# A change to a kernel

A Trainium2 kernel in Tile for eight cores. Each change is traced through the code before it is run; then its result is given, and at the end why.

## The reference

~~~python
import numpy as np
import jax
import jax.numpy as jnp
def _softmax(x, axis=-1):
    return jax.nn.softmax(x, axis=axis)
def _gelu(x):
    return jax.nn.gelu(x, approximate=True)
def _silu(x):
    return jax.nn.silu(x)
def _sigmoid(x):
    return jax.nn.sigmoid(x)
def _layernorm(x, axis=-1, eps=1e-05):
    m = jnp.mean(x, axis=axis, keepdims=True)
    v = jnp.var(x, axis=axis, keepdims=True)
    return (x - m) / jnp.sqrt(v + eps)
def _scatter_add(tgt, idx, src, axis=0):
    return tgt.at[idx].add(src)
def _segment_sum(src, seg, n):
    return jax.ops.segment_sum(src, seg, n)
kernel_name = 'mk_seq_preln_d1_jaxref_r8_d3fe8d'
def setup_float32(seed: int=0):
    np.random.seed(seed)
    _w = jnp.asarray
    def _L0_attn_setup():
        import jax, jax.numpy as jnp
        import numpy as np
        H = 8
        LN_EPS = 1e-05
        key = jax.random.key(0)
        ks = jax.random.split(key, 4)
        B, S, D = (4, 256, 128)
        x = jax.random.normal(ks[0], (B, S, D), dtype=jnp.float32)
        sc = 1.0 / np.sqrt(D)
        Wq = jax.random.normal(ks[1], (D, D), dtype=jnp.float32) * sc
        Wk = jax.random.normal(ks[2], (D, D), dtype=jnp.float32) * sc
        Wv = jax.random.normal(ks[3], (D, D * H), dtype=jnp.float32) * sc
        return {'x': x, 'Wq': Wq, 'bq': jnp.zeros((D,), jnp.float32), 'Wk': Wk, 'bk': jnp.zeros((D,), jnp.float32), 'Wv': Wv, 'bv': jnp.zeros((D * H,), jnp.float32), 'gamma': jnp.ones((D,), jnp.float32), 'beta': jnp.zeros((D,), jnp.float32)}
    _L0_attn_in = _L0_attn_setup()
    def _L0_ffn_setup():
        import jax, jax.numpy as jnp
        import numpy as np
        NUM_EXPERTS = 8
        TOP_K = 2
        D_MODEL = 128
        D_HID = 512
        BATCH, SEQ = (2, 256)
        key = jax.random.key(0)
        ks = jax.random.split(key, 5)
        s = 0.02
        return {'x': jax.random.normal(ks[0], (BATCH, SEQ, D_MODEL), dtype=jnp.float32), 'Wg': jax.random.normal(ks[1], (D_MODEL, NUM_EXPERTS), dtype=jnp.float32) * s, 'bg': jnp.zeros((NUM_EXPERTS,), dtype=jnp.float32), 'W0': jax.random.normal(ks[2], (NUM_EXPERTS, D_MODEL, D_HID), dtype=jnp.float32) * s, 'b0': jnp.zeros((NUM_EXPERTS, D_HID), dtype=jnp.float32), 'W1': jax.random.normal(ks[3], (NUM_EXPERTS, D_MODEL, D_HID), dtype=jnp.float32) * s, 'b1': jnp.zeros((NUM_EXPERTS, D_HID), dtype=jnp.float32), 'W2': jax.random.normal(ks[4], (NUM_EXPERTS, D_HID, D_MODEL), dtype=jnp.float32) * s, 'b2': jnp.zeros((NUM_EXPERTS, D_MODEL), dtype=jnp.float32)}
    _L0_ffn_in = _L0_ffn_setup()
    _d = {'L0_attn_x': _L0_attn_in['x'], 'L0_attn_Wq': _L0_attn_in['Wq'], 'L0_attn_bq': _L0_attn_in['bq'], 'L0_attn_Wk': _L0_attn_in['Wk'], 'L0_attn_bk': _L0_attn_in['bk'], 'L0_attn_Wv': _L0_attn_in['Wv'], 'L0_attn_bv': _L0_attn_in['bv'], 'L0_attn_gamma': _L0_attn_in['gamma'], 'L0_attn_beta': _L0_attn_in['beta'], 'L0_ffn_Wg': _L0_ffn_in['Wg'], 'L0_ffn_bg': _L0_ffn_in['bg'], 'L0_ffn_W0': _L0_ffn_in['W0'], 'L0_ffn_b0': _L0_ffn_in['b0'], 'L0_ffn_W1': _L0_ffn_in['W1'], 'L0_ffn_b1': _L0_ffn_in['b1'], 'L0_ffn_W2': _L0_ffn_in['W2'], 'L0_ffn_b2': _L0_ffn_in['b2']}
    _x0 = _d['L0_attn_x']
    _d['L0_attn_x'] = jax.random.normal(jax.random.fold_in(jax.random.key(0), 1), (2, 2048, 128), dtype=_x0.dtype)
    del _x0
    return _d
def reference_float32(L0_attn_x, L0_attn_Wq, L0_attn_bq, L0_attn_Wk, L0_attn_bk, L0_attn_Wv, L0_attn_bv, L0_attn_gamma, L0_attn_beta, L0_ffn_Wg, L0_ffn_bg, L0_ffn_W0, L0_ffn_b0, L0_ffn_W1, L0_ffn_b1, L0_ffn_W2, L0_ffn_b2):
    def _L0_attn_ref(x, Wq, bq, Wk, bk, Wv, bv, gamma, beta):
        import jax, jax.numpy as jnp
        import numpy as np
        H = 8
        LN_EPS = 1e-05
        B, S, D = x.shape
        dk = D // H
        mu = jnp.mean(x, axis=-1, keepdims=True)
        var = jnp.mean(jnp.square(x - mu), axis=-1, keepdims=True)
        xn = (x - mu) * jax.lax.rsqrt(var + LN_EPS) * gamma + beta
        q = (xn @ Wq + bq).reshape(B, S, H, dk).transpose(0, 2, 1, 3)
        k = (xn @ Wk + bk).reshape(B, S, H, dk).transpose(0, 2, 1, 3)
        v = (xn @ Wv + bv).reshape(B, S, H, D).transpose(0, 2, 1, 3)
        scores = jnp.einsum('bhsd,bhtd->bhst', q, k) / jnp.sqrt(jnp.asarray(dk, x.dtype))
        p = jax.nn.softmax(scores, axis=-1)
        att = jnp.einsum('bhst,bhtd->bhsd', p, v)
        out = att.reshape(S, B, D, H).sum(axis=-1).reshape(B, S, D)
        return out
    def _L0_ffn_ref(x, Wg, bg, W0, b0, W1, b1, W2, b2):
        import jax, jax.numpy as jnp
        import numpy as np
        NUM_EXPERTS = 8
        TOP_K = 2
        D_MODEL = 128
        D_HID = 512
        BATCH, SEQ = (2, 256)
        n, s, d = x.shape
        gate_logits = x @ Wg + bg
        top_vals, top_idx = jax.lax.top_k(gate_logits, TOP_K)
        w = jax.nn.softmax(top_vals, axis=-1)
        combine = jnp.sum(jax.nn.one_hot(top_idx, NUM_EXPERTS, dtype=x.dtype) * w[..., None], axis=-2)
        xf = x.reshape(n * s, d)
        h = jnp.einsum('td,edh->eth', xf, W0) + b0[:, None, :]
        g = jax.nn.silu(jnp.einsum('td,edh->eth', xf, W1) + b1[:, None, :])
        y = jnp.einsum('eth,ehd->etd', h * g, W2) + b2[:, None, :]
        out = jnp.einsum('te,etd->td', combine.reshape(n * s, NUM_EXPERTS), y)
        return out.reshape(n, s, d)
    x = L0_attn_x
    x = x + _L0_attn_ref(_layernorm(x, axis=-1), L0_attn_Wq, L0_attn_bq, L0_attn_Wk, L0_attn_bk, L0_attn_Wv, L0_attn_bv, L0_attn_gamma, L0_attn_beta)
    x = x + _L0_ffn_ref(_layernorm(x, axis=-1), L0_ffn_Wg, L0_ffn_bg, L0_ffn_W0, L0_ffn_b0, L0_ffn_W1, L0_ffn_b1, L0_ffn_W2, L0_ffn_b2)
    return x
_drawn_inputs = setup_float32
def setup_float32(seed=0):
    import zlib
    import numpy as np
    out = dict(_drawn_inputs(seed))
    spreads = {'L0_attn_bq': (0.0, 0.1),
     'L0_attn_bk': (0.0, 2.0),
     'L0_attn_bv': (0.0, 0.1),
     'L0_attn_gamma': (1.0, 0.2),
     'L0_attn_beta': (0.0, 0.1),
     'L0_ffn_bg': (0.0, 0.1),
     'L0_ffn_b0': (0.0, 0.8),
     'L0_ffn_b1': (0.0, 0.8),
     'L0_ffn_b2': (0.0, 0.493)}
    factors = {'L0_ffn_W0': 6.904, 'L0_ffn_W1': 6.964, 'L0_ffn_W2': 6.312}
    for name, (base, spread) in spreads.items():
        noise = np.random.default_rng([zlib.crc32(name.encode()), seed]).standard_normal(out[name].shape)
        drawn = base * np.exp(spread * noise) if base else spread * noise
        out[name] = jnp.asarray(drawn.astype(out[name].dtype))
    for name, factor in factors.items():
        out[name] = (out[name] * factor).astype(out[name].dtype)
    return out
def setup_inputs():
    return {k: jnp.asarray(v).astype(jnp.bfloat16) for k, v in setup_float32(0).items()}
def reference(**inputs):
    out = reference_float32(**{k: v.astype(jnp.float32) for k, v in inputs.items()})
    return jax.tree.map(lambda v: v.astype(jnp.bfloat16), out)
~~~

## The kernel

This version passes the check below.

~~~python
import numpy as np
import concourse.bass as bass
import concourse.tile as tile
from concourse import mybir
from concourse.masks import make_identity
F32 = mybir.dt.float32
BF16 = mybir.dt.bfloat16
F16 = mybir.dt.float16
U32 = mybir.dt.uint32
AF = mybir.ActivationFunctionType
OP = mybir.AluOpType
AX = mybir.AxisListType
EPS = 1e-5
SHIFT = 7.0
def input_shard_spec():
    hp = ("core_b", "hbm")
    return {
        "L0_attn_x": ("core_a", None, None),
        "L0_attn_Wq": (None, hp),
        "L0_attn_bq": (hp,),
        "L0_attn_Wk": (None, hp),
        "L0_attn_bk": (hp,),
        "L0_attn_Wv": (None, hp),
        "L0_attn_bv": (hp,),
    }
def kernel(tc, ins, outs):
    nc = tc.nc
    x = ins["L0_attn_x"]
    out = outs[0]
    pe, dve, act, pool, sp = nc.tensor, nc.vector, nc.scalar, nc.gpsimd, nc.sync
    import contextlib
    with contextlib.ExitStack() as st:
        cst = st.enter_context(tc.sbuf_pool(name="cst", bufs=1))
        wrk = st.enter_context(tc.sbuf_pool(name="wrk", bufs=2))
        slw = st.enter_context(tc.sbuf_pool(name="slw", bufs=1))
        ppool = st.enter_context(tc.sbuf_pool(name="pp", bufs=8))
        psS = st.enter_context(tc.psum_pool(name="psS", bufs=2))
        psP = st.enter_context(tc.psum_pool(name="psP", bufs=1))
        xt = cst.tile([128, 16, 128], BF16, name="xt")
        xsrc = x[0].rearrange("(p n) d -> p n d", n=16)
        wk = cst.tile([128, 32], BF16, name="wk")
        wq = cst.tile([128, 32], BF16, name="wq")
        wv = cst.tile([128, 256], BF16, name="wv")
        gba = cst.tile([128, 1], BF16, name="gba")
        gbb = cst.tile([128, 1], BF16, name="gbb")
        bqr = cst.tile([1, 32], BF16, name="bqr")
        bvr = cst.tile([8, 32], BF16, name="bvr")
        xr = cst.tile([128, 2, 2, 128], BF16, name="xr")
        sp.dma_start(out=xt[:, 0:4, :], in_=xsrc[:, 0:4, :])
        sp.dma_start(out=gba[:], in_=ins["L0_attn_gamma"][:].rearrange("(p o) -> p o", o=1))
        act.dma_start(out=wq[:], in_=ins["L0_attn_Wq"][:, :])
        act.dma_start(out=wk[:], in_=ins["L0_attn_Wk"][:, :])
        sp.dma_start(out=xt[:, 4:8, :], in_=xsrc[:, 4:8, :])
        sp.dma_start(out=gbb[:], in_=ins["L0_attn_beta"][:].rearrange("(p o) -> p o", o=1))
        sp.dma_start(out=bqr[:], in_=ins["L0_attn_bq"][:].rearrange("(o c) -> o c", o=1))
        sp.dma_start(out=wv[:], in_=ins["L0_attn_Wv"][:, :])
        sp.dma_start(out=xt[:, 8:12, :], in_=xsrc[:, 8:12, :])
        sp.dma_start(out=xt[:, 12:16, :], in_=xsrc[:, 12:16, :])
        sp.dma_start(out=bvr[:], in_=ins["L0_attn_bv"][:].rearrange("(c k) -> k c", k=8))
        pid = sp.partition_id()
        xrows = x[0][bass.ds((pid % 4) * 512, 512), :]
        w1s = cst.tile([128, 8, 512], BF16, name="w1s")
        w0s = cst.tile([128, 8, 512], BF16, name="w0s")
        w2s = cst.tile([128, 8, 4, 128], BF16, name="w2s")
        w1b = cst.tile([128, 8, 512], BF16, name="w1b")
        w0b = cst.tile([128, 8, 512], BF16, name="w0b")
        W0, W1, W2 = ins["L0_ffn_W0"], ins["L0_ffn_W1"], ins["L0_ffn_W2"]
        wg = cst.tile([128, 8], BF16, name="wg")
        wgb = cst.tile([128, 8], BF16, name="wgb")
        b2 = cst.tile([8, 128], BF16, name="b2")
        for k in range(2):
            es = slice(4 * k, 4 * k + 4)
            for ws, wb, W in ((w1s, w1b, W1), (w0s, w0b, W0)):
                sp.dma_start(out=ws[0:127, es], in_=W[es, 0:127, :].rearrange("e d h -> d e h"))
                sp.dma_start(out=wb[0:127, es], in_=W[es, 127:128, :].rearrange("e o h -> o e h").broadcast_to([127, 4, 512]))
            if k == 0:
                sp.dma_start(out=w1s[127:128, :, :], in_=ins["L0_ffn_b1"][:, :].unsqueeze(0))
                sp.dma_start(out=w0s[127:128, :, :], in_=ins["L0_ffn_b0"][:, :].unsqueeze(0))
                sp.dma_start(out=xr[:], in_=xrows.rearrange("(h p u) d -> p h u d", h=2, u=2))
                sp.dma_start(out=wg[0:127], in_=ins["L0_ffn_Wg"][0:127, :])
                dve.memset(wgb[:], 0.0)
                sp.dma_start(out=wgb[0:127], in_=ins["L0_ffn_Wg"][127:128, :].broadcast_to([127, 8]))
                sp.dma_start(out=wg[127:128], in_=ins["L0_ffn_bg"][:].unsqueeze(0))
                sp.dma_start(out=b2[:], in_=ins["L0_ffn_b2"][:, :])
        for k in range(2):
            es = slice(4 * k, 4 * k + 4)
            sp.dma_start(out=w2s[:, es], in_=W2[es, :, :].rearrange("e (j p) d -> p e j d", p=128))
        scr = cst.tile([128, 1], F32, name="scr")
        zz = cst.tile([128, 512], BF16, name="zz")
        idb = cst.tile([128, 128], BF16, name="idb")
        idf = cst.tile([128, 128], F32, name="idf")
        amat = cst.tile([128, 128], F32, name="amat")
        gw = cst.tile([128, 128], F32, name="gw")
        wvf = cst.tile([128, 32], F32, name="wvf")
        gv = cst.tile([128, 32], F32, name="gv")
        ones1 = cst.tile([8, 128], BF16, name="ones1")
        oneb = cst.tile([1, 1], BF16, name="oneb")
        mhalf = cst.tile([128, 8], F32, name="mhalf")
        ebase = cst.tile([128, 1], F32, name="ebase")
        mone = cst.tile([128, 1], F32, name="mone")
        vall = cst.tile([128, 16, 2, 17], F16, name="vall")
        sgn = cst.tile([128, 2], F32, name="sgn")
        iota = cst.tile([128, 8], F32, name="iota")
        res01 = cst.tile([128, 2, 128], BF16, name="res01")
        res2 = cst.tile([128, 128], BF16, name="res2")
        res3 = cst.tile([128, 128], BF16, name="res3")
        res = [res01[:, 0], res01[:, 1], res2[:], res3[:]]
        okt = [cst.tile([128, 8], BF16, name=f"okt{k}") for k in range(2)]
        gd1 = cst.tile([128, 8], BF16, name="gd1")
        gd2 = cst.tile([128, 8], BF16, name="gd2")
        onec = cst.tile([128, 1], BF16, name="onec")
        idh = cst.tile([128, 128], F16, name="idh")
        kT = cst.tile([128, 2048], BF16, name="kT")
        qT = [cst.tile([128, 2048], BF16, name=f"qT{h}") for h in range(2)]
        xff = [cst.tile([128, 128], F32, name=f"xff{u}") for u in range(4)]
        ET = mybir.EngineType
        st.enter_context(tc.manual_schedule(engines={ET.PE, ET.Activation, ET.DVE, ET.Pool, ET.SP}))
        dve.memset(idb[:], 0.0)
        pool.affine_select(out=idb[:], in_=idb[:], compare_op=OP.not_equal, fill=1.0, base=0, pattern=[[-1, 128]], channel_multiplier=1)
        dve.memset(scr[:], 1.0)
        act.activation(scr[:], scr[:], AF.Exp)
        dve.memset(zz[:], 0.0)
        def warm(n, tag):
            wm = psP.tile([128, 512], F32, name="wm", tag=tag)
            for _ in range(n):
                pe.matmul(wm[:], zz[:, 0:128], zz[:], start=True, stop=True)
        warm(2, "y")
        warm(2, "h")
        dve.memset(gw[:, 32:96], 0.0)
        dve.tensor_copy(idf[:], idb[:])
        dve.tensor_scalar(amat[:], idf[:], 1.0 / 128.0, None, OP.subtract)
        KPAD = float(np.array([0x3F803F80], dtype=np.uint32).view(np.float32)[0])
        assert -4.0 * SHIFT / 32.0 == -0.875
        QPAD = float(np.array([0xBF60BF60], dtype=np.uint32).view(np.float32)[0])
        def pad(t, c0, c1, v):
            pool.memset(t[96:128, c0 * 512 : c1 * 512].bitcast(F32), v)
        pad(kT, 0, 1, KPAD)
        pad(qT[0], 0, 1, QPAD)
        pool.memset(oneb[:], 1.0)
        pool.memset(mhalf[:], -0.5)
        pool.memset(vall[:], 1.0)
        pool.memset(mone[:], -1.0)
        pool.memset(ones1[:], 1.0)
        pool.memset(ebase[:], 2.718281828459045)
        pad(qT[0], 1, 2, QPAD)
        pad(kT, 1, 4, KPAD)
        for e in range(8):
            pool.memset(iota[:, e : e + 1], float(e))
        for k in range(2):
            pool.memset(sgn[:, k : k + 1], k - 0.5)
        for u in range(4):
            pool.memset(xff[u][:, 127:128], 1.0)
        for u in range(2):
            pool.memset(okt[u][:], 1.0)
        pool.memset(onec[:], 1.0)
        gbf = cst.tile([128, 2], F32, name="gbf")
        wh = cst.tile([128, 3, 96], BF16, name="wh")
        wvh = cst.tile([128, 32], BF16, name="wvh")
        wvl = cst.tile([128, 32], BF16, name="wvl")
        wr3 = cst.tile([128, 2, 96], BF16, name="wr3")
        bq3 = cst.tile([1, 2, 96], BF16, name="bq3")
        wl = cst.tile([128, 3, 96], BF16, name="wl")
        qb = cst.tile([128, 2], F32, name="qb")
        bvb = cst.tile([128, 32], F32, name="bvb")
        xrb = cst.tile([128, 2, 2, 128], F32, name="xrb")
        xT = cst.tile([128, 2048], BF16, name="xT")
        Rb = cst.tile([96, 2048], F32, name="Rb")
        stt_ = cst.tile([128, 16, 6], F32, name="bnst")
        mv = cst.tile([128, 16, 2], F32, name="mv")
        vv = cst.tile([128, 16], F32, name="vv")
        rr = cst.tile([128, 16], F32, name="rr")
        wps = {}
        def prep_w0():
            dve.tensor_copy(gbf[:, 0:1], gba[:])
        def prep_w1():
            dve.tensor_scalar(gw[:, 0:32], wk[:], gbf[:, 0:1], None, OP.mult)
            dve.tensor_scalar(gw[:, 32:128].rearrange("p (h c) -> p h c", c=48)[:, :, 0:16], wq[:].rearrange("p (h c) -> p h c", h=2), gbf[:, 0:1], None, OP.mult)
            wps["k"] = psP.tile([128, 128], F32, name="wps", tag="pv")
            pe.matmul(wps["k"][:, 0:96], amat[:], gw[:, 0:96], start=True, stop=True)
            rep = wps["k"][:, 0:96].rearrange("p (a c) -> p a c", a=3).unsqueeze(2).broadcast_to([128, 3, 3, 32])
            act.copy(wh[:].rearrange("p a (r c) -> p a r c", r=3), rep)
        def prep_w2():
            rep = wps["k"][:, 0:96].rearrange("p (a c) -> p a c", a=3).unsqueeze(2).broadcast_to([128, 3, 3, 32])
            dve.tensor_tensor(wl[:].rearrange("p a (r c) -> p a r c", r=3), rep, wh[:].rearrange("p a (r c) -> p a r c", r=3), OP.subtract)
        def prep_qb():
            pool.tensor_copy(idh[:], idb[:])
            pool.memset(wr3[:], 0.0)
            pool.memset(bq3[:], 0.0)
            for h in range(2):
                hs = slice(h * 16, h * 16 + 16)
                pool.tensor_copy(wr3[:, h].rearrange("p (r c) -> p r c", r=3)[:, :, hs], wq[:, hs].unsqueeze(1).broadcast_to([128, 3, 16]))
                pool.tensor_copy(bq3[:, h].rearrange("p (r c) -> p r c", r=3)[:, :, hs], bqr[:, hs].unsqueeze(1).broadcast_to([1, 3, 16]))
        def qb_mm():
            t = psP.tile([128, 2], F32, name="qbp", tag="pv")
            wps["q"] = t
            for h in range(2):
                pe.matmul(t[0:96, h : h + 1], wr3[:, h, :], gbb[:],
                          start=(h == 0), stop=False, skip_group_check=True)
                pe.matmul(t[0:96, h : h + 1], bq3[:, h, :], oneb[:],
                          start=False, stop=(h == 1), skip_group_check=True)
        def prep_qb2():
            dve.tensor_copy(qb[0:96, :], wps["q"][0:96, :])
        def prep_v():
            dve.tensor_copy(gbf[:, 1:2], gbb[:])
            dve.tensor_reduce(wvf[:], wv[:].rearrange("p (c k) -> p c k", k=8), AX.X, OP.add)
            dve.tensor_scalar(gv[:], wvf[:], gbf[:, 0:1], None, OP.mult)
            t = psP.tile([128, 64], F32, name="wvp", tag="h")
            wps["v"] = t
        def prep_v1():
            pe.matmul(wps["v"][:, 0:32], amat[:], gv[:], start=True, stop=True)
        def prep_v2():
            t = wps["v"][:, 0:32]
            dve.tensor_copy(wvh[:], t)
            dve.tensor_tensor(wvl[:], t, wvh[:], OP.subtract)
        def prep_bv2():
            t = wps["v"][:, 32:64]
            wps["b"] = t
            pe.matmul(t, gbf[:, 1:2].broadcast_to([128, 128]), wvf[:], start=True, stop=False)
            pe.matmul(t, ones1[:], bvr[:], start=False, stop=True)
        def prep_bv4():
            dve.tensor_copy(bvb[:], wps["b"])
        def prep_bv3():
            for h in range(2):
                pool.tensor_tensor(
                    xrb[:, h].rearrange("p u (a b) -> p (u a) b", b=16), xr[:, h].rearrange("p u (a b) -> p (u a) b", b=16),
                    bvb[:, h * 16 : h * 16 + 16].unsqueeze(1).broadcast_to([128, 16, 16]), OP.add)
        def stats(c, now=True):
            ns = range(4 * c, 4 * c + 4)
            cs = slice(4 * c, 4 * c + 4)
            for n in ns:
                dve.bn_stats(stt_[:, n, :], xt[:, n, :])
            for n in ns:
                dve.bn_aggr(mv[:, n, :], stt_[:, n, :])
            dve.tensor_scalar(vv[:, cs], mv[:, cs, 1], 1.0 + EPS, EPS * EPS, OP.mult, OP.add)
            if now:
                rpow(c)
        def stats_a(c):
            for n in range(4 * c, 4 * c + 4):
                dve.bn_stats(stt_[:, n, :], xt[:, n, :])
        def stats_b(c):
            cs = slice(4 * c, 4 * c + 4)
            for n in range(4 * c, 4 * c + 4):
                dve.bn_aggr(mv[:, n, :], stt_[:, n, :])
            dve.tensor_scalar(vv[:, cs], mv[:, cs, 1], 1.0 + EPS, EPS * EPS, OP.mult, OP.add)
        def rpow(c):
            cs = slice(4 * c, 4 * c + 4)
            pool.tensor_tensor(rr[:, cs], vv[:, cs], mhalf[:, 0:4], OP.pow)
        PT = {}
        def trans(c, eng, tag):
            th = psP.tile([128, 512], BF16, name="th", tag=tag)
            for k in range(4):
                pe.transpose(th[:, k * 128 : k * 128 + 128], xt[:, 4 * c + k, :], idb[:])
            eng(xT[:, c * 512 : c * 512 + 512], th[:])
        def rbc_mm(c, tag="h"):
            rp = psP.tile([128, 512], F32, name="rp", tag=tag)
            PT[("r", c)] = rp
            for k in range(4):
                n = 4 * c + k
                pe.transpose(rp[0:96, k * 128 : k * 128 + 128], rr[:, n : n + 1].broadcast_to([128, 96]), idf[:])
        def rbc_ev(c, eng):
            eng(Rb[:, c * 512 : c * 512 + 512], PT.pop(("r", c))[0:96, :])
        def rbc(c, eng):
            rbc_mm(c)
            rbc_ev(c, eng)
        def proj_mm(j, c, ps):
            sl = slice(c * 512, c * 512 + 512)
            pe.matmul(ps[0:96, :], wh[:, j, :], xT[:, sl], start=True, stop=False)
            pe.matmul(ps[0:96, :], wl[:, j, :], xT[:, sl], start=False, stop=True)
        def k_part(tk, ps, lo, hi, o=0):
            dve.tensor_tensor(tk[:, lo:hi], ps[0:96, lo:hi], Rb[0:96, o + lo : o + hi], OP.mult)
        def k_part2(tk, lo, hi, o=0):
            sl = slice(o + lo, o + hi)
            dve.tensor_copy(kT[0:96, sl], tk[:, lo:hi])
            pool.tensor_tensor(kT[64:96, sl], tk[64:96, lo:hi], kT[64:96, sl], OP.subtract)
        def proj_tmp(c, ps):
            tmp = wrk.tile([96, 512], F32, name="ptmp", tag="ptmp", bufs=3)
            dve.tensor_tensor(tmp[:], ps[0:96, :], Rb[:, c * 512 : c * 512 + 512], OP.mult)
            return tmp
        def proj_hi(j, c, tmp, eng):
            sl = slice(c * 512, c * 512 + 512)
            if j == 0:
                (act.copy if eng is act else eng.tensor_copy)(kT[0:96, sl], tmp[:])
            elif eng is act:
                act.activation(qT[j - 1][0:96, sl], tmp[:], AF.Identity, bias=qb[0:96, j - 1 : j])
            else:
                eng.tensor_scalar(qT[j - 1][0:96, sl], tmp[:], qb[0:96, j - 1 : j], None, OP.add)
        def proj_lo(j, c, tmp, eng):
            sl = slice(c * 512, c * 512 + 512)
            if j == 0:
                eng.tensor_tensor(kT[64:96, sl], tmp[64:96, :], kT[64:96, sl], OP.subtract)
            else:
                dst = qT[j - 1][32:64, sl]
                eng.scalar_tensor_tensor(dst, tmp[32:64, :], qb[32:64, j - 1 : j], dst, OP.add, OP.subtract)
        def proj_a(j, c, tag):
            ps = psP.tile([128, 512], F32, name="pj", tag=tag)
            proj_mm(j, c, ps)
            PT[(j, c)] = proj_tmp(c, ps)
        def proj_a1(j, c, tag):
            ps = psP.tile([128, 512], F32, name="pj", tag=tag)
            PT[(j, c)] = ps
            pe.matmul(ps[0:96, :], wh[:, j, :], xT[:, c * 512 : c * 512 + 512], start=True, stop=False)
        def proj_a2(j, c):
            ps = PT[(j, c)]
            pe.matmul(ps[0:96, :], wl[:, j, :], xT[:, c * 512 : c * 512 + 512], start=False, stop=True)
            PT[(j, c)] = proj_tmp(c, ps)
        def proj_b(j, c, hi, lo):
            tmp = PT.pop((j, c))
            proj_hi(j, c, tmp, hi)
            proj_lo(j, c, tmp, lo)
        def proj_b1(j, c):
            proj_hi(j, c, PT[(j, c)], dve)
        def proj_b2(j, c):
            proj_lo(j, c, PT[(j, c)], dve)
        def proj_all(j, c, tag, hi, lo):
            ps = psP.tile([128, 512], F32, name="pj", tag=tag)
            proj_mm(j, c, ps)
            tmp = proj_tmp(c, ps)
            proj_hi(j, c, tmp, hi)
            proj_lo(j, c, tmp, lo)
        def vproj(c, tag):
            vp = psP.tile([128, 8, 32], F32, name="vp", tag=tag)
            PT[("v", c)] = vp
            for k in range(8):
                n = 8 * c + k
                tsl = slice(n * 128, n * 128 + 128)
                pe.matmul(vp[:, k, :], xT[:, tsl], wvh[:], start=(k == 0), stop=False, skip_group_check=True)
                pe.matmul(vp[:, k, :], xT[:, tsl], wvl[:], start=False, stop=(k == 7), skip_group_check=True)
        def vproj_b(c):
            cs = slice(8 * c, 8 * c + 8)
            vp = PT.pop(("v", c))
            dve.tensor_tensor(vall[:, cs, :, 0:16], vp[:].rearrange("p k (h c) -> p k h c", h=2),
                              rr[:, cs].unsqueeze(2).unsqueeze(3).broadcast_to([128, 8, 2, 16]), OP.mult)
        wgf = cst.tile([128, 8], F32, name="wgf")
        b2h = cst.tile([8, 128], BF16, name="b2h")
        b2f = cst.tile([8, 128], BF16, name="b2f")
        def prep_expert(e):
            for ws, wb in ((w1s, w1b), (w0s, w0b)):
                pool.tensor_tensor(ws[0:127, e, :], ws[0:127, e, :], wb[0:127, e, :], OP.subtract)
        def prep_gate():
            pool.tensor_tensor(wgf[:], wg[:], wgb[:], OP.subtract)
            pool.tensor_scalar(b2f[:], b2[:], 2.0, None, OP.mult)
            pool.tensor_scalar(b2h[:], b2[:], 0.5, None, OP.mult)
        P_ = {}
        S_ = {}
        PV = {}
        ST = {}
        def qk(un, st, keep=0):
            hl, u = un // 2, un % 2
            s = psS.tile([128, 1024], F32, name="S", tag="S")
            if keep:
                pe.matmul(s[:, 0:keep], kT[:, 0:128], qT[0][:, 0:keep], start=True, stop=True)
            for k, (i, c) in enumerate(st):
                o = u * 1024 + c * 512
                pe.matmul(s[:, k * 512 : k * 512 + 512], kT[:, i * 128 : i * 128 + 128], qT[hl][:, o : o + 512], start=True, stop=True)
            S_[(un, tuple(st))] = s
        def ex(un, st):
            s = S_.pop((un, tuple(st)))
            p = ppool.tile([128, 1024], F16, name="p", tag="p")
            act.activation(p[:], s[:], AF.Exp, scale=0.25)
            P_[(un, tuple(st))] = p
        def pvs(un, st, stop=False):
            hl = un // 2
            first = un not in PV
            if first:
                PV[un] = psP.tile([128, 8, 17], F32, name="pvt", tag="pv" if un else "h")
            pv = PV[un]
            p = P_.pop((un, tuple(st)))
            for k, (i, c) in enumerate(st):
                for m in range(4):
                    pe.matmul(pv[:, c * 4 + m, :], p[:, k * 512 + m * 128 : k * 512 + m * 128 + 128], vall[:, i, hl, :],
                              start=(first and k == 0 and m == 0), stop=stop, skip_group_check=True)
        def pre_a(un):
            hl, u = un // 2, un % 2
            pv = PV.pop(un)
            rec = wrk.tile([128, 8], F32, name="rec")
            dve.reciprocal(rec[:], pv[:, :, 16])
            x1 = wrk.tile([128, 128], F32, name="x1")
            x1v = x1[:].rearrange("p (a b) -> p a b", a=8)
            dve.tensor_tensor(x1v, pv[:, :, 0:16], rec[:].unsqueeze(2).broadcast_to([128, 8, 16]), OP.mult)
            ST[un] = dict(x1=x1, rec=rec, silu=un == 3)
        def check(un):
            rec = ST[un]["rec"]
            pool.tensor_scalar(gd1[:], rec[:], 1.6e-5, None, OP.is_gt)
            pool.tensor_scalar(gd2[:], rec[:], 16.0, None, OP.is_lt)
            pool.tensor_tensor(gd1[:], gd1[:], gd2[:], OP.mult)
            pool.tensor_tensor(okt[0][:], okt[0][:], gd1[:], OP.mult)
        FL = {}
        def verdict(k, tag):
            v = psP.tile([1, 1], F32, name="vd", tag=tag)
            for j in range(8):
                pe.matmul(v[:], onec[:], okt[k][:, j : j + 1], start=(j == 0), stop=(j == 7))
            FL["v"] = v
        def verdict2(k):
            fi = cst.tile([1, 1], mybir.dt.int32, name=f"vi{k}")
            dve.tensor_scalar(fi[:], FL["v"][:], 1023.5, None, OP.is_lt)
            FL[k] = fi
        def flag(k):
            return nc.values_load_multi_w_load_instructions(FL[k][0:1, 0:1], min_val=0, max_val=1, bass_reorder=False)[1][0]
        def slow_att(un):
            hl, u = un // 2, un % 2
            pv = psP.tile([128, 8, 17], F32, name="pvt", tag="pv")
            PV[un] = pv
            for m in range(8):
                qs = qT[hl][:, u * 1024 + m * 128 : u * 1024 + m * 128 + 128]
                mx = wrk.tile([128, 4], F32, name="mx")
                def score(c):
                    sc = psP.tile([128, 512], F32, name="sc", tag="gh"[c % 2])
                    pe.matmul(sc[:], qs, kT[:, c * 512 : c * 512 + 512], start=True, stop=True)
                    return sc
                for c in range(4):
                    dve.tensor_reduce(mx[:, c : c + 1], score(c)[:], AX.X, OP.max)
                nm = wrk.tile([128, 1], F32, name="nm")
                dve.tensor_reduce(nm[:], mx[:], AX.X, OP.max)
                dve.tensor_scalar(nm[:], nm[:], -0.25, None, OP.mult)
                for c in range(4):
                    p = wrk.tile([128, 512], F16, name="p2")
                    act.activation(p[:], score(c)[:], AF.Exp, scale=0.25, bias=nm[:])
                    pt = psP.tile([128, 512], F16, name="pt", tag="y")
                    for j in range(4):
                        pe.transpose(pt[:, j * 128 : j * 128 + 128], p[:, j * 128 : j * 128 + 128], idh[:])
                    ps = wrk.tile([128, 512], F16, name="ps")
                    dve.tensor_copy(ps[:], pt[:])
                    for j in range(4):
                        i = c * 4 + j
                        pe.matmul(pv[:, m, :], ps[:, j * 128 : j * 128 + 128], vall[:, i, hl, :],
                                  start=(m == 0 and i == 0), stop=(m == 7 and i == 15), skip_group_check=True)
        slow_ = False
        def slow(un):
            nonlocal wrk, slow_
            slow_ = True
            fast, wrk = wrk, slw
            slow_att(un)
            pre_a(un)
            ST[un]["silu"] = True
            pre_a2(un)
            pre_a3(un)
            pre_b(un)
            pre_c(un)
            gate_a(un)
            gate_b(un)
            gate_c(un)
            gate_d(un)
            rs_ = slw.tile([128, 128], BF16, name="rs_")
            ST[un]["res"] = rs_
            for e in range(8):
                ffn_upg(un, e)
                ffn_uph(un, e)
                ffn_nl(un, e)
                ffn_nl2(un, e)
                ffn_down(un, e)
                ffn_acc(un, e)
            pool.tensor_copy(res[un], rs_[:])
            wrk = fast
        def pre_a2(un):
            hl, u = un // 2, un % 2
            x1 = ST[un]["x1"]
            (pool if un in (1, 2) else dve).tensor_tensor(x1[:], x1[:], xrb[:, hl, u, :], OP.add)
        def pre_a3(un):
            x1 = ST[un]["x1"]
            bs = wrk.tile([128, 6], F32, name="bs")
            m2 = wrk.tile([128, 2], F32, name="m2")
            dve.bn_stats(bs[:], x1[:])
            dve.bn_aggr(m2[:], bs[:])
            ve = wrk.tile([128, 1], F32, name="ve")
            dve.tensor_scalar(ve[:], m2[:, 1:2], EPS, None, OP.add)
            rs = wrk.tile([128, 1], F32, name="rs")
            pool.tensor_tensor(rs[:], ve[:], mhalf[:, 0:1], OP.pow)
            ST[un].update(m2=m2, rs=rs)
        def pre_b(un):
            d = ST[un]
            xn = xff[un]
            dve.tensor_scalar(xn[:, 0:127], d["x1"][:, 0:127], d["m2"][:, 0:1], d["rs"][:], OP.subtract, OP.mult)
        def pre_c(un, tag="y", between=None):
            d = ST[un]
            xn = xff[un]
            tp = psP.tile([128, 128], F32, name="tp", tag=tag)
            pe.transpose(tp[:], xn[:], idf[:])
            xTb = wrk.tile([128, 128], BF16, name="xTb")
            xTf = wrk.tile([128, 128], F32, name="xTf")
            dve.tensor_copy(xTb[:], tp[:])
            if between:
                between()
            dve.tensor_copy(xTf[:], tp[:])
            d["xTb"], d["xTf"] = xTb, xTf
        def gate_a(un, tag="y"):
            gate_a1(un, tag)
            gate_a2(un)
            gate_a3(un)
            gate_a4(un)
        def gate_a1(un, tag):
            d = ST[un]
            lg = psP.tile([128, 8], F32, name="lg", tag=tag)
            pe.matmul(lg[:], d["xTf"][:], wgf[:], start=True, stop=True)
            d["lg"] = lg
        def gate_a2(un):
            d = ST[un]
            lg = d["lg"]
            lgs = wrk.tile([128, 8], F32, name="lgs")
            dve.tensor_copy(lgs[:], lg[:])
            d["lgs"] = lgs
        def gate_a3(un):
            d = ST[un]
            d["m8"] = wrk.tile([128, 8], F32, name="m8")
            dve.max(d["m8"][:], d["lgs"][:])
        def gate_a4(un):
            d = ST[un]
            d["i8"] = wrk.tile([128, 8], U32, name="i8")
            dve.max_index(d["i8"][:], d["m8"][:], d["lgs"][:])
        def gate_b(un):
            d = ST[un]
            m8, i8 = d["m8"], d["i8"]
            df = wrk.tile([128, 1], F32, name="df")
            pool.tensor_tensor(df[:], m8[:, 1:2], m8[:, 0:1], OP.subtract)
            e_ = wrk.tile([128, 1], F32, name="ex")
            pool.tensor_tensor(e_[:], ebase[:], df[:], OP.pow)
            idx = wrk.tile([128, 2], F32, name="idx")
            pool.tensor_copy(idx[:], i8[:, 0:2])
            sm = wrk.tile([128, 1], F32, name="sm")
            pool.tensor_scalar(sm[:], e_[:], 1.0, 1.0 if d["silu"] else 2.0, OP.add, OP.mult)
            w1 = wrk.tile([128, 1], F32, name="w1")
            pool.tensor_tensor(w1[:], sm[:], mone[:], OP.pow)
            w2 = wrk.tile([128, 1], F32, name="w2")
            pool.tensor_tensor(w2[:], w1[:], e_[:], OP.mult)
            c1 = wrk.tile([128, 8], F32, name="c1")
            cc = wrk.tile([128, 8], F32, name="cc")
            pool.tensor_scalar(c1[:], iota[:], idx[:, 0:1], w1[:], OP.is_equal, OP.mult)
            pool.tensor_scalar(cc[:], iota[:], idx[:, 1:2], w2[:], OP.is_equal, OP.mult)
            pool.tensor_tensor(cc[:], cc[:], c1[:], OP.add)
            ccb = wrk.tile([128, 8], BF16, name="ccb")
            pool.tensor_copy(ccb[:], cc[:])
            d["cc"], d["ccb"] = cc, ccb
        def gate_b0(un):
            d = ST[un]
            df = wrk.tile([128, 1], F32, name="df")
            dve.tensor_tensor(df[:], d["m8"][:, 1:2], d["m8"][:, 0:1], OP.subtract)
            d["df"] = df
        def gate_b1(un):
            d = ST[un]
            th = wrk.tile([128, 1], F32, name="thd")
            act.activation(th[:], d["df"][:], AF.Tanh, scale=0.5)
            d["th"] = th
        def gate_b2(un):
            d = ST[un]
            oh = wrk.tile([128, 2, 8], F32, name="oh")
            dve.tensor_tensor(oh[:], iota[:].unsqueeze(1).broadcast_to([128, 2, 8]), d["i8"][:, 0:2].unsqueeze(2).broadcast_to([128, 2, 8]), OP.is_equal)
            oa = wrk.tile([128, 8], F32, name="oa")
            ob = wrk.tile([128, 8], F32, name="ob")
            dve.tensor_tensor(ob[:], oh[:, 1], oh[:, 0], OP.subtract)
            dve.tensor_tensor(oa[:], oh[:, 0], oh[:, 1], OP.add)
            cc = wrk.tile([128, 8], F32, name="cc")
            ccb = wrk.tile([128, 8], BF16, name="ccb")
            dve.scalar_tensor_tensor(ccb[:], ob[:], d["th"][:], oa[:], OP.mult, OP.add)
            dve.scalar_tensor_tensor(cc[:], ob[:], d["th"][:], oa[:], OP.mult, OP.add)
            d["cc"], d["ccb"] = cc, ccb
        def gate_c(un, tag="y"):
            d = ST[un]
            ct = psP.tile([8, 128], BF16, name="ct", tag=tag)
            pe.transpose(ct[:], d["ccb"][:], idb[:])
            cts = wrk.tile([8, 128], BF16, name="cts")
            d["cts"], d["ct"] = cts, ct
            if un != 3 or slow_:
                gate_c2(un)
        def gate_c2(un):
            d = ST[un]
            dve.tensor_copy(d["cts"][:], d["ct"][:])
        def gate_d(un, tag="y"):
            d = ST[un]
            bp = psP.tile([128, 128], F32, name="bp", tag=tag)
            pe.matmul(bp[:], d["cts"][:], (b2 if d["silu"] else b2f)[:], start=True, stop=True)
            d["bp"] = bp
            if un != 3 or slow_:
                gate_d2(un)
        def gate_d2(un):
            d = ST[un]
            dve.tensor_tensor(d["x1"][:], d["x1"][:], d["bp"][:], OP.add)
        def ffn_upg(un, e, big=False):
            d = ST[un]
            if big:
                gh = psS.tile([128, 1024], F32, name="S", tag="S")
                g, h = gh[:, 0:512], gh[:, 512:1024]
            else:
                g = psP.tile([128, 512], F32, name="g", tag="g")[:]
                h = psP.tile([128, 512], F32, name="h", tag="h")[:]
            d[("gh", e)] = (g, h)
            for j in range(4):
                pe.matmul(g[:, j * 128 : j * 128 + 128], w1s[:, e, j * 128 : j * 128 + 128], d["xTb"][:], start=(j == 0), stop=(j == 3), skip_group_check=True)
        def ffn_uph(un, e, xs=None):
            d = ST[un]
            xs = d["xTb"][:] if xs is None else xs
            h = d[("gh", e)][1]
            for j in range(4):
                pe.matmul(h[:, j * 128 : j * 128 + 128], w0s[:, e, j * 128 : j * 128 + 128], xs, start=(j == 0), stop=(j == 3), skip_group_check=True)
        def ffn_nl(un, e, between=None):
            d = ST[un]
            g, h = d.pop(("gh", e))
            if d["silu"] or un == 2 and e >= 5:
                f = 2.0 if not d["silu"] else 1.0 if slow_ else 0.5
                sl = wrk.tile([128, 512], BF16, name="sl", bufs=8)
                act.activation(sl[:], g, AF.Silu)
                if between:
                    between()
                if e in (1, 2, 4, 5, 6, 7) and (un, e) != (2, 5) or f == 2.0 and e != 5:
                    hc = wrk.tile([128, 512], BF16, name="hc", bufs=6)
                    act.activation(hc[:], h, AF.Copy, scale=f)
                    h = hc[:]
                d[("s", e)] = (sl, h)
            else:
                t = wrk.tile([128, 512], F32, name="t")
                act.activation(t[:], g, AF.Tanh, scale=0.5)
                s = wrk.tile([128, 512], F32, name="s")
                dve.scalar_tensor_tensor(s[:], t[:], 1.0, g, OP.add, OP.mult)
                d[("s", e)] = (s, h)
        def ffn_nl_a(un, e):
            d = ST[un]
            g, h = d.pop(("gh", e))
            sl = wrk.tile([128, 512], BF16, name="sl", bufs=8)
            act.activation(sl[:], g, AF.Silu)
            d[("s", e)] = (sl, h)
            d[("gh", e)] = (g, h)
        def ffn_nl_b(un, e):
            d = ST[un]
            d.pop(("gh", e))
            sl, h = d[("s", e)]
            hc = wrk.tile([128, 512], BF16, name="hc", bufs=6)
            act.activation(hc[:], h, AF.Copy, scale=0.5)
            d[("s", e)] = (sl, hc[:])
        def ffn_nl2(un, e):
            d = ST[un]
            s, h = d.pop(("s", e))
            uu = wrk.tile([128, 512], BF16, name="uu", bufs=4)
            if not slow_ and (un, e) in ((2, 5), (3, 0), (3, 3)):
                dve.scalar_tensor_tensor(uu[:], s[:], 2.0 if un == 2 else 0.5, h, OP.mult, OP.mult)
            else:
                dve.tensor_tensor(uu[:], s[:], h, OP.mult)
            d[("u", e)] = uu
        def ffn_down(un, e, tag="y"):
            d = ST[un]
            uu = d.pop(("u", e))
            y = psP.tile([128, 128], F32, name="yt", tag=tag) if tag else psS.tile([128, 1024], F32, name="S", tag="S")[:, 0:128]
            for j in range(4):
                pe.matmul(y[:, :], uu[:, j * 128 : j * 128 + 128], w2s[:, e, j, :], start=(j == 0), stop=(j == 3))
            d[("y", e)] = y
        def ffn_acc(un, e):
            d = ST[un]
            y = d.pop(("y", e))
            acc = d["x1"]
            if e == 7:
                if "res" not in d:
                    d["res"] = res[un]
                acc = d["res"]
            dve.scalar_tensor_tensor(acc if e == 7 and acc is res[un] else acc[:], y[:, :], d["cc"][:, e : e + 1], d["x1"][:], OP.mult, OP.add)
        outr = out[:, :, :].rearrange("b s d -> (b s) d").rearrange("(r h p u) d -> h p r (u d)", r=8, h=2, u=2)
        def send(id, src, n, dst):
            evt = cst.tile([128, 8, n], BF16, name=f"ev{id}")
            with tc.collective(replica_groups=[list(range(8))], shared_outs=[evt[:]], sems=1) as cc:
                (recv,) = cc.sems
                cc.remote_dma_broadcast_einops(evt[:], src, remote_sem=recv, repeat="R p f -> S p R f")
                cc.wait_inc(recv, 16, acquire=[evt[:]])
            sp.dma_start(out=dst, in_=evt[:])
        acp, dcp = act.copy, dve.tensor_copy
        A = [[(0, 0), (1, 0)], [(2, 0), (3, 0)], [(0, 1), (1, 1)], [(2, 1), (3, 1)]]
        F = [[(i, 0), (i, 1)] for i in range(16)]
        for n in range(4):
            dve.bn_stats(stt_[:, n, :], xt[:, n, :])
            if n == 1:
                prep_w0()
        trans(0, acp, "g")
        warm(3, "h")
        stats_b(0)
        rpow(0)
        prep_w1()
        th1 = psP.tile([128, 512], BF16, name="th", tag="y")
        for k in range(4):
            pe.transpose(th1[:, k * 128 : k * 128 + 128], xt[:, 4 + k, :], idb[:])
        stats_a(1)
        stats_b(1)
        prep_qb()
        rpow(1)
        prep_w2()
        rbc(0, acp)
        k0 = psS.tile([128, 1024], F32, name="S", tag="S")
        q0 = psS.tile([128, 1024], F32, name="S", tag="S")
        proj_mm(1, 0, q0[:, 0:512])
        qb_mm()
        proj_mm(0, 0, k0[:, 0:512])
        acp(xT[:, 512:1024], th1[:])
        for n in (8, 9):
            dve.bn_stats(stt_[:, n, :], xt[:, n, :])
        tq = proj_tmp(0, q0[:, 0:512])
        tk = wrk.tile([96, 512], F32, name="ptmp", tag="ptmp", bufs=3)
        prep_qb2()
        k_part(tk, k0, 0, 256)
        rbc_mm(1)
        proj_hi(1, 0, tq, act)
        k_part2(tk, 0, 256)
        k_part(tk, k0, 256, 512)
        p1 = psP.tile([128, 512], F32, name="pj", tag="y")
        proj_mm(1, 1, p1)
        proj_lo(1, 0, tq, dve)
        rbc_ev(1, acp)
        trans(2, acp, "g")
        trans(3, acp, "pv")
        qk(0, A[0])
        k_part2(tk, 256, 512)
        ex(0, A[0])
        tq = proj_tmp(1, p1)
        pad(qT[0], 2, 4, QPAD)
        p2 = psP.tile([128, 512], F32, name="pj", tag="h")
        proj_mm(0, 1, p2)
        qk(0, A[1])
        p1 = psP.tile([128, 512], F32, name="pj", tag="g")
        proj_mm(0, 2, p1)
        p3 = psP.tile([128, 512], F32, name="pj", tag="pv")
        proj_hi(1, 1, tq, dve)
        ex(0, A[1])
        dve.bn_stats(stt_[:, 10, :], xt[:, 10, :])
        proj_lo(1, 1, tq, dve)
        tk = wrk.tile([96, 512], F32, name="ptmp", tag="ptmp", bufs=3)
        k_part(tk, p2, 0, 256, 512)
        dve.bn_stats(stt_[:, 11, :], xt[:, 11, :])
        k_part2(tk, 0, 256, 512)
        for n in range(8, 12):
            dve.bn_aggr(mv[:, n, :], stt_[:, n, :])
        k_part(tk, p2, 256, 512, 512)
        dve.tensor_scalar(vv[:, 8:12], mv[:, 8:12, 1], 1.0 + EPS, EPS * EPS, OP.mult, OP.add)
        rpow(2)
        k_part2(tk, 256, 512, 512)
        qk(0, A[2])
        ex(0, A[2])
        prep_v()
        stats_a(3)
        stats_b(3)
        rpow(3)
        pad(qT[1], 0, 4, QPAD)
        qk(0, A[3])
        proj_mm(0, 3, p3)
        ex(0, A[3])
        qk(0, F[4])
        prep_v1()
        prep_v2()
        rbc_mm(2, "y")
        PT[(0, 3)] = None
        seq = [(un, F[i]) for un in range(4) for i in range(16)]
        seq[0:4] = [(0, st) for st in A]
        ev = {}
        def k3_mm():
            PT["k3"] = p3
        def k3_tmp():
            PT[(0, 3)] = proj_tmp(3, PT["k3"])
        def at(g, f, *a):
            ev.setdefault(g, []).append((f, a))
        def k2_ev():
            PT[(0, 2)] = proj_tmp(2, p1)
            proj_b(0, 2, dve, pool)
        at(4, rbc_ev, 2, acp)
        at(4, prep_bv2)
        at(4, k2_ev)
        at(4, prep_bv4)
        at(5, rbc_mm, 3, "y")
        at(5, k3_mm)
        at(6, rbc_ev, 3, acp)
        at(5, vproj, 0, "h")
        at(5, vproj_b, 0)
        at(6, k3_tmp)
        at(6, proj_b, 0, 3, dve, pool)
        at(9, vproj, 1, "g")
        at(9, vproj_b, 1)
        at(8, prep_gate)
        for j, c, g1, g2, g3, tag in ((1, 2, 7, 8, 9, "pv"), (2, 0, 9, 10, 11, "y"), (1, 3, 11, 12, 13, "g"),
                                      (2, 1, 13, 14, 15, "y"), (2, 2, 15, 16, 23, "g"), (2, 3, 17, 19, 27, "h")):
            at(g1, proj_a1, j, c, tag)
            at(g2, proj_a2, j, c)
            if c < 2 or j < 2:
                at(g3, proj_b, j, c, dve, dve)
            else:
                at(g3, proj_b1, j, c)
                at(g3 + 2, proj_b2, j, c)
        at(12, prep_bv3)
        for e, g in enumerate((9, 11, 12, 17, 22, 24, 26, 28)):
            at(g, prep_expert, e)
        for un in range(3):
            o = 16 * (un + 1)
            at(o, pre_a, un)
            at(o, pre_a2, un)
            at(o, pre_a3, un)
            at(o + 2 * (un > 0), pre_b, un)
            at(o + 3, pre_c, un)
            at(o + 4, gate_a, un)
            at(o + 4, gate_b, un)
            at(o + 10, gate_c, un)
            at(o + 12, gate_d, un)
            for e in range(8):
                s5 = un == 2 and e == 5
                at(o + 4 + 2 * e + s5, ffn_upg, un, e)
                at(o + 4 + 2 * e + s5, ffn_uph, un, e)
                late = 4 if un == 2 and e == 5 else 0
                at(o + 4 + 2 * e + late, ffn_nl, un, e)
                at(o + 4 + 2 * e + max(late, e == 7), ffn_nl2, un, e)
                g = o + 7 + 2 * e + (e == 6)
                at(g, ffn_down, un, e)
                at(g, ffn_acc, un, e)
            at(o + 2, check, un)
        order0 = (gate_c, gate_d, ffn_uph, pre_c, pre_a2, None, ffn_nl, pre_a3, pre_b, gate_a, gate_b, ffn_nl2, ffn_down, ffn_acc)
        order_b = (ffn_uph, ffn_acc, ffn_nl, gate_a, gate_b, ffn_nl2)
        for g in range(4, 64):
            evs = ev.get(g, [])
            def run(*fs):
                for f, a in evs:
                    if f in fs:
                        f(*a)
            if g == 63:
                evs = [(f, a) for f, a in evs if f is not ffn_acc or a[1] == 4]
            ex(*seq[g])
            last = g % 16 == 0
            if g % 16 == 4 and g > 16:
                qk(*seq[g + 1])
                run(ffn_upg)
                run(ffn_down)
                pvs(*seq[g - 1])
            else:
                if g % 16 != 6:
                    run(ffn_upg)
                if g < 16 or g % 16 == 1:
                    qk(*seq[g + 1])
                for k in {4: (), 5: (), 6: (0, 1), 7: (2,), 8: (3, 4), 9: (5,), 10: (6, 7), 11: (8,), 12: (9, 10), 13: (11,), 14: (12, 13)}.get(g, (g - 1,)):
                    pvs(*seq[k], stop=last)
                run(pre_a)
                if g % 16 == 5 and g > 16:
                    for f, a in ev[g + 1]:
                        if f is ffn_upg:
                            f(*a)
                    qk(*seq[g + 2])
                if 16 <= g < 63 and g % 16 not in (1, 5, 6, 7, 9, 11, 13, 15):
                    qk(*seq[g + 1])
            order = tuple(pre_b if f is None and g % 16 == 2 else f for f in order0 if g % 16 != 2 or f is not pre_b)
            for f in (order_b if g % 16 == 4 and g > 16 else order):
                run(f)
                if f is ffn_uph and g % 16 in (4, 6, 8, 10, 12, 14) and 16 < g < 62:
                    qk(*seq[g + 2])
            for f, a in evs:
                if f not in order0 and f not in (ffn_upg, pre_a):
                    f(*a)
        rest = [x for g in range(64, 80) for x in ev.get(g, [])]
        def rem(f, e):
            for f_, a in rest:
                if f_ is f and a[1] == e:
                    f(*a) if f is not ffn_upg else f(*a, True)
        def wsm(n):
            wm = psP.tile([128, 512], F32, name="wms", tag="pv")
            for _ in range(n):
                pe.matmul(wm[:], zz[:, 0:128], zz[:], start=True, stop=True)
        pvs(*seq[63], stop=True)
        pre_a(3)
        rem(ffn_upg, 6)
        rem(ffn_uph, 6)
        check(3)
        pre_a2(3)
        pre_a3(3)
        rem(ffn_upg, 7)
        rem(ffn_uph, 7)
        rem(ffn_nl, 5)
        rem(ffn_nl2, 5)
        rem(ffn_nl, 6)
        wsm(2)
        verdict(0, "pv")
        verdict2(0)
        rem(ffn_nl, 7)
        ffn_down(2, 5, "y")
        pre_b(3)
        rem(ffn_nl2, 6)
        ffn_acc(2, 5)
        def pre_c2():
            FL["f"] = flag(0)
            ffn_down(2, 6, None)
            ffn_acc(2, 6)
        pre_c(3, "pv", pre_c2)
        fA = FL["f"]
        with tc.If(fA == 0, preferred_fallthrough_block=True) as cond:
            ffn_upg(3, 0)
            ffn_nl_a(3, 0)
            rem(ffn_nl2, 7)
            ffn_upg(3, 1, True)
            ffn_uph(3, 1)
            ffn_uph(3, 0)
            ffn_nl2(3, 0)
            ffn_nl(3, 1)
            ffn_upg(3, 2, True)
            ffn_uph(3, 2)
            gate_a1(3, "pv")
            gate_a2(3)
            gate_a3(3)
            gate_b0(3)
            gate_a4(3)
            ffn_down(2, 7, "y")
            ffn_acc(2, 7)
            ffn_nl(3, 2, lambda: gate_b1(3))
            ffn_upg(3, 3)
            ffn_uph(3, 3)
            ffn_nl(3, 3)
            gate_b2(3)
            def up(e):
                ffn_upg(3, e, True)
                ffn_uph(3, e)
                ffn_nl(3, e)
            up(4)
            ffn_down(3, 0, "y")
            gate_c(3, "pv")
            ffn_nl2(3, 1)
            gate_c2(3)
            ffn_acc(3, 0)
            up(5)
            ffn_nl2(3, 2)
            d3 = ST[3]
            cb = psP.tile([128, 2, 128], F32, name="cb", tag="g")
            for k in range(2):
                pe.matmul(cb[:, k, :], idb[0:8, 6 + k : 7 + k].broadcast_to([8, 128]), d3["cts"][:], start=(k == 0), stop=(k == 1), skip_group_check=True)
            xc = wrk.tile([128, 2, 128], BF16, name="xc")
            dve.tensor_tensor(xc[:], cb[:], d3["xTb"][:].unsqueeze(1).broadcast_to([128, 2, 128]), OP.mult)
            ffn_down(3, 1, "pv")
            ffn_acc(3, 1)
            ffn_upg(3, 6, True)
            ffn_uph(3, 6, xc[:, 0])
            ffn_nl(3, 6)
            ffn_down(3, 2, "y")
            ffn_nl2(3, 3)
            y67 = psP.tile([128, 128], F32, name="y67", tag="g")
            pe.matmul(y67[:], d3["cts"][:], b2h[:], start=True, stop=False)
            ffn_upg(3, 7, True)
            ffn_uph(3, 7, xc[:, 1])
            ffn_nl(3, 7)
            ffn_nl2(3, 4)
            ffn_acc(3, 2)
            ffn_down(3, 3, "h")
            ffn_down(3, 4, "pv")
            ffn_nl2(3, 5)
            ffn_acc(3, 3)
            ffn_down(3, 5, "y")
            ffn_nl2(3, 6)
            ffn_acc(3, 4)
            ffn_nl2(3, 7)
            for e in (6, 7):
                for j in range(4):
                    pe.matmul(y67[:], d3[("u", e)][:, j * 128 : j * 128 + 128], w2s[:, e, j, :], start=False, stop=(e == 7 and j == 3))
            ffn_acc(3, 5)
            dve.tensor_tensor(res3[:], y67[:], d3["x1"][:], OP.add)
        with cond.Else():
            for un in range(4):
                slow(un)
        send(0, res01[:].rearrange("p u d -> p (u d)"), 256, outr[0])
        send(1, res2[:], 128, outr[1, :, :, 0:128])
        send(2, res3[:], 128, outr[1, :, :, 128:256])
~~~

## The check

Each version is built for the chip and then run in the instruction-level simulator with its race detector on. The run must end, and the outputs must be finite and agree with the reference within bounds. A version can fail by a data race, a semaphore race, a deadlock, NaN or inf, wrong values, a read of memory that it has not written, or a refusal by the build. The simulator fills memory that was never written with NaN and refuses most reads of bytes that still belong to an earlier tile. Tile gives a tile its slot at its first write; tiles of one tag take their slots in the order in which the code first writes them, while other ready work may be reordered; a deadlock over slots is found when the kernel is built.

## Change 1, to the kernel above

~~~diff
--- before.py
+++ after.py
@@ -763,8 +763,8 @@
         at(5, vproj_b, 0)
         at(6, k3_tmp)
         at(6, proj_b, 0, 3, dve, pool)
-        at(9, vproj, 1, "g")
-        at(9, vproj_b, 1)
+        at(14, vproj, 1, "g")
+        at(14, vproj_b, 1)
         at(8, prep_gate)
         for j, c, g1, g2, g3, tag in ((1, 2, 7, 8, 9, "pv"), (2, 0, 9, 10, 11, "y"), (1, 3, 11, 12, 13, "g"),
                                       (2, 1, 13, 14, 15, "y"), (2, 2, 15, 16, 23, "g"), (2, 3, 17, 19, 27, "h")):
~~~

### Trace

1. Single hunk. `at(9, vproj, 1, "g")` and `at(9, vproj_b, 1)` become `at(14, ...)`. Touched: PSUM tag "g" (bufs=1, tile `vp` of [128, 8, 32] F32), reads of `xT`, `wvh`, `wvl` and `rr[:, 8:16]`, and the DVE write to `vall[:, 8:16, :, 0:16]`. Shapes and operands do not change; only the group in which the code is issued does.

2. Place inside group 14. `vproj` and `vproj_b` are not in `order0`, nor are they `ffn_upg` or `pre_a`. They are therefore called by the trailing loop `for f, a in evs: if f not in order0 and f not in (ffn_upg, pre_a): f(*a)`, which comes after the `pvs` calls of the same group. In that loop they precede `proj_a2(2, 1)`, because their `at` lines come first.

3. Tag "g": could the later claim deadlock? Earlier holders are `trans(0, acp, "g")`, then `trans(2, acp, "g")`, then `p1` (read by `k2_ev` in group 4), then `proj_a1(1, 3)` in group 11. That tile gets its second matmul in group 12, where `proj_a2` ends in `proj_tmp`, the last read. `proj_b(1, 3)` in group 13 uses only the SBUF tmp. So in group 14 the slot is released by work already issued. `vp` is written by sixteen matmuls and read by `vproj_b` in the same group. The next claimant is `proj_a1(2, 2)` in group 16, after that read. No cycle over "g".

4. Engine order around it: DVE runs `vproj_b` after the PE's `vproj`, which waits only on the group 12 `proj_tmp`. The PE's next item, `proj_a2(2, 1)`, accumulates into a "y" tile opened in group 13. That is a different bank from `vp`, so the `start=(k == 0)` of `vproj` cannot clear its bits; the Trainium skill's PSUM page confines such a clear to one bank. Inputs: `xT` columns 1024 to 2047 come from `trans(2)` and `trans(3)`, and `rr[:, 8:16]` from `rpow(2)` and `rpow(3)`, all before group 4. These are present.

5. Who reads `vall[:, 8:16]`, and when? `pvs` reads `vall[:, i, hl, :]` for the i in its step. `seq[0:4] = A` covers tiles 0 to 3, and `seq[i]` is `F[i]` for i from 4 to 15, so index equals tile there. The table gives first trip 6: (0, 1); then 7: (2,), 8: (3, 4), 9: (5,), 10: (6, 7), 11: (8,), 12: (9, 10), 13: (11,), 14: (12, 13). Group 15 uses the default and takes 14; group 16 takes 15 with `stop`.

6. Before the change, group 9 filled tiles 8 to 15, ahead of the group 11 read. Now tiles 8, 9, 10, 11, 12 and 13 are read in groups 11 to 14 and the write follows, after the `pvs` of 12 and 13. Only tiles 14 and 15 are read after it in unit 0.

7. What do those early reads find? `pool.memset(vall[:], 1.0)` wrote the whole tile in the setup, so the bytes are written and belong to this tile: no NaN and no unwritten read. Is the late write a race? The code issues the reads first, and Tile orders a later write to the same tile behind earlier reads. The result is orderly and stale, not racing.

8. Size of the error: for unit 0, six of sixteen key tiles, 768 of 2048 keys, contribute 1.0 in every one of the 16 value columns in place of the projected V. After division by the sum, this adds the softmax mass of those keys, about 0.375 for even weights, and drops their true contribution. `x1` keeps the offset on all 128 features of unit 0's rows. The layernorm for the FFN removes a common shift, but `ffn_acc` adds on top of `x1`, so the output keeps it.

9. Could the guard rescue it? `check(0)` tests `rec`, from column 16 of `pv`. Column 16 of `vall` is always 1.0 and `vproj_b` writes only 0:16, so the sums are right and this change gives the guard no reason to take the `Else`. Units 1 to 3 read `vall` from group 17 on, after the write, and are correct.

10. Weighing: slot order, bank use and inputs close. The one fault is certain on every schedule: unit 0 attends over placeholder ones for tiles 8 to 13. The values are finite, and an offset of a few tenths over a quarter of the rows should exceed any bf16-level bound. The forecast is wrong values.

Verdict before the run: it gives wrong values (chance of passing: 2 in 100).

### Result

The version gave wrong values.

~~~text
AssertionError: relative error 1.920240e-01 > 2e-2
assert 0.19202404798150582 < 0.02
~~~

## Trying a fix

Steps 6 to 8 found this fault: the relative error 1.920240e-01 against 2e-2 is the late `vall[:, 8:16]`. A repair must put unit 0's reads of tiles 8 to 13 after group 14; moving those `pvs` calls to group 15 keeps both changed lines.

~~~diff
--- before.py
+++ after.py
@@ -823,5 +823,5 @@
                 if g < 16 or g % 16 == 1:
                     qk(*seq[g + 1])
-                for k in {4: (), 5: (), 6: (0, 1), 7: (2,), 8: (3, 4), 9: (5,), 10: (6, 7), 11: (8,), 12: (9, 10), 13: (11,), 14: (12, 13)}.get(g, (g - 1,)):
+                for k in {4: (), 5: (), 6: (0, 1), 7: (2,), 8: (3, 4), 9: (5,), 10: (6, 7), 11: (), 12: (), 13: (), 14: (), 15: (8, 9, 10, 11, 12, 13, 14)}.get(g, (g - 1,)):
                     pvs(*seq[k], stop=last)
                 run(pre_a)
~~~

Every read of `vall` tiles 8 to 15 now follows `vproj_b(1)`, and each index from 0 to 15 is still taken once. The new risk is `ppool`: when group 15 issues `ex`, the tiles p of 8 to 15 are live, exactly its `bufs=8`. Tile 7's `pvs` ran in group 10, and group 15's `pvs` frees seven before `ex` of group 16. The accumulation in "h" stays open as before. No deadlock is expected. Chance of passing: 94 in 100.

The patched version passed the check.

The pass confirms that moving the reads of tiles 8 to 13 to group 15 cures the fault, and that eight live p tiles fit; the patched version was not run on a chip. It gives up the spread of those `pvs` calls over groups 11 to 14.

"A repair must put unit 0's reads of tiles 8 to 13 after group 14" is false: moving the two `at` lines to group 10, ahead of group 11's read, would also order them, untested.

## Why change 1 failed

The deciding rule is that Tile orders conflicting accesses to one tile as the code issues them: a reader issued before the writer gets the old contents. Before the change, `vproj_b(1)` in group 9 stood ahead of the first read of its half of `vall` in group 11, and only that place protected the reads. A chip would compute the same wrong values (not run).

The trace in hindsight. Step 6 decided it by setting the read table against the moved write. Recounted, its tiles 8 to 13 and step 8's 768 of 2048 keys hold.

Step 3 is false in "The next claimant is `proj_a1(2, 2)` in group 16": the tuple `(2, 2, 15, 16, 23, "g")` puts `proj_a1` in group 15, and group 16 is its `proj_a2`. The slot conclusion survives, since `vproj_b` reads `vp` in group 14, and the patched version, which leaves the claims on "g" as they were, was built and passed.

The result settles the size question that step 10 left at "should exceed": the error does exceed the bound. It also bears out the slot conclusion of step 3 and step 7, as the message reports neither a deadlock nor a race.

To carry over. When a producer's group in a hand-written schedule is moved, list every group that reads the part of the buffer that it writes and check that the write is issued before the first of those reads; a buffer prefilled with a constant turns a late write into finite wrong values.
